# A change to a kernel

A Trainium2 kernel in raw Bass. Each change is traced through the code before it is run; then its result is given, and at the end why.

## The inputs

From the reference program:

~~~python
kernel_name = 'mk_flamingo_gated_d4_seqx_r8_0932b4'
~~~

The reference program's inputs, by name, type and shape:

~~~text
x: float32 [32, 56, 128]
ctx_1024: float32 [32, 1500, 128]
fside_1x16xSxS2_0: float32 [1, 16, 56, 1500]
mask_Bx1xSxS2_ik1: int32 [32, 1, 56, 1500]
mask_Bx1xSxS2_fk0: float32 [32, 1, 56, 1500]
g_xattn: float32 [4]
g_ffn: float32 [4]
L0_xattn_W_q: float32 [128, 128]
L0_xattn_b_q: float32 [128]
L0_xattn_W_k: float32 [128, 128]
L0_xattn_b_k: float32 [128]
L0_xattn_W_v: float32 [128, 128]
L0_xattn_b_v: float32 [128]
L0_xattn_W_o: float32 [128, 128]
L0_xattn_b_o: float32 [128]
L0_ffn_fast_b: float32 [16, 16]
L0_ffn_w_fc: float32 [512, 128]
L0_ffn_w_proj: float32 [128, 512]
L0_ffn_u: float32 [512, 16]
L0_ffn_v: float32 [16, 128]
L0_ffn_gate: float32 []
L1_xattn_w_q: float32 [128, 128]
L1_xattn_w_k: float32 [128, 128]
L1_xattn_w_v: float32 [128, 128]
L1_xattn_w_o: float32 [128, 128]
L1_ffn_gate_weight: float32 [8, 128]
L1_ffn_shared_gate_up: float32 [1876, 128]
L1_ffn_shared_down: float32 [128, 938]
L1_ffn_experts_gate_up: float32 [8, 1876, 128]
L1_ffn_experts_down: float32 [8, 128, 938]
L2_xattn_wq: float32 [128, 1024]
L2_xattn_wk: float32 [128, 1024]
L2_xattn_wv: float32 [128, 1024]
L2_xattn_wo: float32 [1024, 128]
L2_xattn_bo: float32 [128]
L2_xattn_w1: float32 [128, 512]
L2_xattn_b1: float32 [512]
L2_xattn_w2: float32 [512, 128]
L2_xattn_b2: float32 [128]
L2_xattn_ln1_g: float32 [128]
L2_xattn_ln1_b: float32 [128]
L2_xattn_ln2_g: float32 [128]
L2_xattn_ln2_b: float32 [128]
L2_ffn_router_w: float32 [8, 128]
L2_ffn_router_b: float32 [8]
L2_ffn_expert_weights: float32 [8, 128, 128]
L3_xattn_Wq: float32 [128, 128]
L3_xattn_bq: float32 [128]
L3_xattn_Wk: float32 [128, 128]
L3_xattn_bk: float32 [128]
L3_xattn_Wv: float32 [128, 128]
L3_xattn_bv: float32 [128]
L3_xattn_Wo: float32 [128, 128]
L3_xattn_bo: float32 [128]
L3_ffn_router_w: float32 [128, 8]
L3_ffn_router_b: float32 [8]
L3_ffn_expert_w: float32 [8, 128, 128]
L3_ffn_expert_b: float32 [8, 128]
~~~

## The kernel

This version passes the check below. Parts that the changes do not touch are left out, as marked.

~~~python
import itertools
import math
from contextlib import ExitStack
import numpy as np
import concourse.bass as bass
from concourse import mybir
F32 = mybir.dt.float32
I32 = mybir.dt.int32
BF16 = mybir.dt.bfloat16
ALU = mybir.AluOpType
ACT = mybir.ActivationFunctionType
AX = mybir.AxisListType
B, S, KEYS, D = 32, 56, 1500, 128
# ... lines 14 to 21 left out
THIRD = KEYS // 3
# ... lines 23 to 89 left out
def norm(nc, g, name, gate=None, out=None, twice=None, only_y=None, rows=None, twice_in=None):
    r = scope(nc, name)
    with r.ctx:
# ... lines 93 to 98 left out
        py = r.ps("py", [128, NQ, 512])
# ... lines 100 to 104 left out
        with nc.Block() as block:
# ... lines 106 to 158 left out
            def _(act):
                if out is not None:
                    return
                for rd in range(rounds):
                    act.wait_ge(var_ready, rd + 1)
                    act.activation(sd[:], sd[:], ACT.Sqrt).then_inc(sd_ready, 1)
                    for q in range(NQ):
# ... lines 166 to 170 left out
                        if not affine:
                            act.activation(g.xn_t[:, cols], px[:, q, 0:QUAD], ACT.Copy).then_inc(copied, 1)
# ... lines 173 to 190 left out
def turned_attention(nc, g, name, a, w, mode):
    r = scope(nc, name)
    add = mode == "add"
    with r.ctx:
# ... lines 195 to 203 left out
        k_parts = r.sb("k_parts", [D, 3, KEYS], BF16)
# ... lines 205 to 219 left out
        (wq_in, wkv_in, const_in, k_in_first, ones_ready, bias_ready, q_turned, q_ready, q_split, q_stored, q_in_even, q_in_odd, blocks_ready,
         ctx_in_even, ctx_in_odd, k_turned, high_ready, rest_ready, mid_ready, low_ready, k_stored, k_in_even, k_in_odd,
         v_turned, v_ready, mask_in_even, mask_in_odd, push_ready, scores_ready, logits_ready, neg_ready, dve_lowered, act_lowered,
         pt_ready, exp_ready, pv_ready, mixed_ready, sums_ready, inv_ready, inv_wide, attn_ready, y_ready, y_copied) = (
            r.sem(n) for n in (
                "wq_in", "wkv_in", "const_in", "k_in_first", "ones_ready", "bias_ready", "q_turned", "q_ready", "q_split", "q_stored", "q_in_even",
                "q_in_odd", "blocks_ready", "ctx_in_even", "ctx_in_odd", "k_turned", "high_ready", "rest_ready",
                "mid_ready", "low_ready", "k_stored", "k_in_even", "k_in_odd", "v_turned", "v_ready", "mask_in_even", "mask_in_odd",
# ... lines 228 to 245 left out
        with nc.Block() as block:
            @block.sync
            def _(sp):
# ... lines 249 to 260 left out
                def store_keys(n):
                    sp.wait_ge(low_ready, 3 * (n + 1))
                    sp.dma_start(a["k_scratch"][n % 2].rearrange("a f k -> f a k"), k_parts[:]).then_inc(k_stored, 16)
                def load_keys(n):
                    scratch = a["k_scratch"][n % 2]
                    sp.wait_ge(k_stored, 16 * (n + 1))
# ... lines 267 to 274 left out
                def load_first_keys():
                    sp.wait_ge(k_stored, 16)
# ... lines 277 to 310 left out
            def _(pool):
# ... lines 312 to 330 left out
                def split(n):
                    for i in range(3):
                        cols = slice(i * THIRD, (i + 1) * THIRD)
                        pool.wait_ge(rest_ready, 3 * n + i + 1)
                        wait(pool, k_stored, 16 * n)
                        pool.tensor_copy(k_parts[:, 1, cols], k_rest[:, cols]).then_inc(mid_ready, 1)
                        pool.wait_ge(mid_ready, 3 * n + i + 1)
                        pool.tensor_tensor(k_parts[:, 2, cols], k_rest[:, cols], k_parts[:, 1, cols],
# ... lines 339 to 487 left out
            def _(act):
# ... lines 489 to 493 left out
                def push(n, h):
                    act.wait_ge(mask_in[n % 2], (n // 2 + 1) * 32)
                    at = shift[:, n % 2, h * HALF:(h + 1) * HALF]
                    act.activation(at, at, ACT.Copy, scale=-1000000.0).then_inc(push_ready, 1)
                def keep(n, i):
                    act.wait_ge(k_turned, 3 * n + i + 1)
                    wait(act, k_stored, 16 * n)
                    act.activation(k_parts[:, 0, i * THIRD:(i + 1) * THIRD], bank(n, i)[:, 0:THIRD], ACT.Identity,
                                   bias=bk[:]).then_inc(high_ready, 1)
# ... lines 503 to 516 left out
                def mix(n):
                    act.wait_ge(pv_ready, 2 * n + 2)
                    wait(act, attn_ready, n)
                    act.activation(mixed[:], po[:, 0:2 * PAIR], ACT.Copy).then_inc(mixed_ready, 1)
# ... lines 521 to 524 left out
                for n in (0, 1):
                    for i in range(3):
                        keep(n, i)
                    for h in range(2 if add else 0):
                        push(n, h)
                for n in range(B):
                    for p in range(HP):
                        before = (n, p - 2) if p > 1 else (n - 1, p + HP - 2)
                        last = (n, p - 1) if p > 0 else (n - 1, HP - 1)
                        for t in range(3):
# ... lines 535 to 540 left out
                            if t == 1 and p < 3 and n + 2 < B:
                                keep(n + 2, p)
# ... lines 543 to 556 left out
            def _(dve):
                def keep(n, i):
                    cols = slice(i * THIRD, (i + 1) * THIRD)
                    dve.wait_ge(high_ready, 3 * n + i + 1)
                    if n == 0:
                        dve.wait_ge(q_ready, NQ)
                    wait(dve, low_ready, 3 * (n - 1) + i + 1)
                    dve.scalar_tensor_tensor(k_rest[:, cols], bank(n, i)[:, 0:THIRD], bk[:], k_parts[:, 0, cols],
                                             ALU.add, ALU.subtract).then_inc(rest_ready, 1)
# ... lines 566 to 610 left out
                for n in (0, 1):
                    for i in range(3):
                        if n == 0:
                            split_queries(i)
                        keep(n, i)
# ... lines 616 to 619 left out
                for n in range(B):
                    for p in range(HP):
                        last = (n, p - 1) if p > 0 else (n - 1, HP - 1)
                        shifted(n, p, 0)
                        if 0 < p < 4 and n + 2 < B:
                            keep(n + 2, p - 1)
# ... lines 626 to 641 left out
def masked_attention(nc, g, name, a, w):
    r = scope(nc, name)
    with r.ctx:
# ... lines 645 to 657 left out
        k_parts = r.sb("k_parts", [D, 2, 3, THIRD], BF16)
# ... lines 659 to 675 left out
        clean_k = (g.xn_t[:, 2 * THIRD:3 * THIRD], clean_late[:])
# ... lines 677 to 690 left out
        (x_away, wq_in, wkv_in, const_in, ones_ready, clean_steps, q_turned, q_ready, q_guarded, q_split, q_stored, q_in_even,
         q_in_odd, blocks_ready, ctx_in0, ctx_in1, ctx_in2, k_turned, raw_k_ready, rough_steps, rough_ready, k_ready,
         high_ready, rest_ready, mid_ready, low_ready, k_stored_even, k_stored_odd, k_in0, k_in1, k_in2, v_turned,
# ... lines 694 to 696 left out
         y_copied, y_stored) = (
            r.sem(n) for n in (
                "x_away", "wq_in", "wkv_in", "const_in", "ones_ready", "clean_steps", "q_turned", "q_ready", "q_guarded",
                "q_split", "q_stored", "q_in_even", "q_in_odd", "blocks_ready", "ctx_in0", "ctx_in1", "ctx_in2",
                "k_turned", "raw_k_ready", "rough_steps", "rough_ready", "k_ready", "high_ready", "rest_ready",
# ... lines 702 to 706 left out
        q_in, k_stored = (q_in_even, q_in_odd), (k_stored_even, k_stored_odd)
# ... lines 708 to 721 left out
        with nc.Block() as block:
            @block.sync
            def _(sp):
# ... lines 725 to 741 left out
                def store_keys(n, i):
                    at = 3 * n + i
                    sp.wait_ge(low_ready, at + 1)
                    sp.dma_start(a["k_scratch"][n % 2].rearrange("a f k -> f a k")[:, :, third(i)],
                                 k_parts[:, at % 2, :, :]).then_inc(k_stored[at % 2], 16)
                def load_keys(n, h, some):
                    at = 2 * n + h
                    if some[0] == 0 and h == 0:
                        for j in range(2):
                            done = 3 * n + 2 - j
                            sp.wait_ge(k_stored[done % 2], 16 * (done // 2 + 1))
# ... lines 753 to 825 left out
            def _(pool):
# ... lines 827 to 840 left out
                def guard(n, i):
                    done = 3 * (6 * n + i)
                    if i < 3:
                        pool.wait_ge(raw_k_ready, 3 * n + i + 1)
                        wait(pool, low_ready, 3 * n + i - 1)
                        raw, to = raw_k[:, (3 * n + i) % 2, :], clean_k[(3 * n + i) % 2]
# ... lines 847 to 863 left out
                def split(n, i):
                    at = 3 * n + i
                    pool.wait_ge(rest_ready, at + 1)
                    pool.tensor_copy(k_parts[:, at % 2, 1, :], clean_k[at % 2]).then_inc(mid_ready, 1)
                    pool.wait_ge(mid_ready, at + 1)
                    pool.tensor_tensor(k_parts[:, at % 2, 2, :], clean_k[at % 2], k_parts[:, at % 2, 1, :],
# ... lines 870 to 969 left out
                        if grp == 0:
                            wait(pe, share_used, n)
                    for c in chunks:
                        for j in range(4):
                            p = 4 * grp + j
                            last = pe.matmul(po[32 * j:32 * j + 32, grp * PAIR:(grp + 1) * PAIR],
                                             v[:, n % 3, c, V1 * p:V1 * p + 32],
                                             probs_t[0:KC, (n * HP + p) % PV_RING, c, :],
                                             start=(c == 0), stop=(c == CH - 1))
                    if chunks[-1] == CH - 1:
                        last.then_inc(pv_ready, 1)
                def weigh_masked(n, grp):
                    if grp == 0:
                        pe.wait_ge(out_t_ready, n + 1)
                    for c in range(CH):
                        for j in range(4):
                            p = 4 * grp + j
                            last = pe.matmul(po[32 * j:32 * j + 32, 2 * PAIR + grp * S:2 * PAIR + (grp + 1) * S],
                                             v[:, n % 3, c, V1 * p:V1 * p + 32], out_t[:, c, :],
                                             start=(c == 0), stop=(c == CH - 1))
                    if grp == 1:
                        last.then_inc(out_ready, 1)
                pe.wait_ge(wkv_in, nsecond)
                pe.wait_ge(q_ready, NQ)
                pe.wait_ge(ones_ready, 2)
                for n in (0, 1):
                    for i in range(3):
                        keys(n, i)
                    for i in range(3):
                        values(n, i)
                FIRST, SECOND = range(0, CH // 2), range(CH // 2, CH)
                for n in range(B):
                    for p in range(HP):
                        prior = (n, p - 2) if p > 1 else (n - 1, p + HP - 2)
                        some = prior[0] >= 0
                        score(n, p, 0)
                        if some:
                            turn(*prior, 0)
                        score(n, p, 1)
                        if some:
                            turn(*prior, 1)
                        if p < 3 and n + 2 < B:
                            keys(n + 2, p)
                        if 3 <= p < 6 and n + 2 < B:
                            values(n + 2, p - 3)
                        if p == 6 and n > 0:
                            sums(n - 1)
                        if some:
                            turn(*prior, 2)
                        if p in (0, 1) and n > 0:
                            weigh_masked(n - 1, p)
                        if p in (2, 3) and n > 0:
                            weigh(n - 1, 1, FIRST if p == 2 else SECOND)
                        if p == 5 and n > 0:
                            widen(n - 1)
                        if p in (6, 7):
                            weigh(n, 0, FIRST if p == 6 else SECOND)
                        if p == 7 and n > 0:
                            out(n - 1)
                for p in (HP - 2, HP - 1):
                    for t in range(3):
                        turn(B - 1, p, t)
                for grp in range(2):
                    weigh_masked(B - 1, grp)
                weigh(B - 1, 1, FIRST)
                weigh(B - 1, 1, SECOND)
                widen(B - 1)
                sums(B - 1)
                out(B - 1)
            @block.scalar
            def _(act):
                act.wait_ge(ones_ready, 2)
                for q in range(NQ):
                    act.wait_ge(q_turned, q + 1)
                    act.activation(q_raw[:, q * QUAD:(q + 1) * QUAD], scores[q // 2][:, q % 2, 0:QUAD], ACT.Identity,
                                   bias=bq[:], scale=scale).then_inc(q_ready, 1)
                def keep(n, i):
                    at = 3 * n + i
                    act.wait_ge(k_turned, at + 1)
                    if at == 0:
# ... lines 1050 to 1055 stand in the diff
                    some = logits[at % 3][:, h * HALF:(h + 1) * HALF]
                    act.activation(some, some, ACT.Identity, bias=neg_top[:, n % 2, p:p + 1]).then_inc(lowered, 1)
                def exp(n, p, t):
                    at = n * HP + p
                    if at == 0 and t == 0:
                        act.wait_ge(q_stored, 16)
                    if t == 0:
                        done = at - PV_RING
                        if done >= 0:
                            act.wait_ge(pv_ready, done // 4 + 1)
                    act.wait_ge(pt_ready, 3 * at + t + 1)
                    act.activation(probs_t[0:KC, at % PV_RING, 4 * t:4 * t + 4, :],
                                   pt[(3 * at + t) % 2][0:KC, 0:QUAD].rearrange("p (c q) -> p c q", c=4),
                                   ACT.Exp).then_inc(exp_ready, 1)
                def count(n):
                    act.wait_ge(masked_ready, 3 * n + 3)
                    act.activation(masked[:, n % 2, :], masked[:, n % 2, :], ACT.Copy,
                                   accum_out=counted[:, n % 2:n % 2 + 1]).then_inc(counted_ready, 1)
                def weigh_share(n):
                    act.wait_ge(share_arg, n + 1)
                    act.activation(share[:], share[:], ACT.Exp).then_inc(share_ready, 1)
                def mix(n):
                    act.wait_ge(pv_ready, 2 * n + 2)
                    act.wait_ge(out_ready, n + 1)
                    wait(act, attn_ready, n)
                    act.activation(mixed[:], po[:, 0:2 * PAIR], ACT.Copy)
                    act.activation(out_sum[:], po[:, 2 * PAIR:3 * PAIR], ACT.Copy).then_inc(po_read, 1)
                def finish(n):
                    act.wait_ge(y_ready, n + 1)
                    wait(act, y_stored, 16 * n)
                    act.activation(y_now, side[:, 0:S], ACT.Identity, bias=bo[:]).then_inc(y_copied, 1)
                for i in range(3):
                    keep(0, i)
                count(0)
                for i in range(3):
                    keep(1, i)
                for n in range(B):
                    for p in range(HP):
                        prior = (n, p - 2) if p > 1 else (n - 1, p + HP - 2)
                        last = (n, p - 1) if p > 0 else (n - 1, HP - 1)
                        if p == 0 and n > 1:
                            finish(n - 2)
                        for t in range(3):
                            if prior[0] >= 0:
                                exp(*prior, t)
                            if t < 2 and last[0] >= 0:
# ... lines 1102 to 1107 stand in the diff
                            mix(n - 1)
                        if p == 5 and n + 1 < B:
                            count(n + 1)
                finish(B - 2)
                for h in range(2):
                    lower(B - 1, HP - 1, h)
                for p in (HP - 2, HP - 1):
                    for t in range(3):
                        exp(B - 1, p, t)
                weigh_share(B - 1)
                mix(B - 1)
                finish(B - 1)
            @block.vector
            def _(dve):
                def clean_queries():
                    limit = -MASKED * scale
                    dve.wait_ge(q_ready, NQ)
                    dve.tensor_scalar(q_good, q_raw[:], 0.0, 0.0, ALU.mult, ALU.is_equal).then_inc(q_guarded, 1)
                    dve.tensor_scalar(q_below, q_raw[:], 0.0, -limit, ALU.min, ALU.max).then_inc(q_guarded, 1)
                    dve.tensor_scalar(q_t, q_raw[:], 0.0, limit, ALU.max, ALU.min).then_inc(q_guarded, 1)
                    dve.wait_ge(q_guarded, 3)
                    dve.tensor_tensor(q_t, q_t, q_below, ALU.add).then_inc(q_guarded, 1)
                    dve.wait_ge(q_guarded, 4)
                    dve.copy_predicated(q_t, q_good, q_raw[:]).then_inc(q_guarded, 1)
                    dve.wait_ge(q_guarded, Q_CLEAN)
                    dve.tensor_copy(q_parts[:, 0, :], q_t).then_inc(q_split, 1)
                    dve.wait_ge(q_split, 1)
                    dve.tensor_tensor(q_t, q_t, q_parts[:, 0, :], ALU.subtract).then_inc(q_split, 1)
                    dve.wait_ge(q_split, 2)
                    dve.tensor_copy(q_parts[:, 1, :], q_t).then_inc(q_split, 1)
                    dve.wait_ge(q_split, 3)
                    dve.tensor_tensor(q_parts[:, 2, :], q_t, q_parts[:, 1, :], ALU.subtract).then_inc(q_split, 1)
                def clean_bias(p):
                    at, low = bias[:, p, :], logits[p % 2]
                    dve.wait_ge(bias_in[p], 16)
                    dve.tensor_scalar(low, at, 0.0, MASKED, ALU.min, ALU.max).then_inc(clean_steps, 1)
                    dve.wait_ge(clean_steps, 3 * p + 1)
                    dve.tensor_scalar(at, at, 0.0, -MASKED, ALU.max, ALU.min).then_inc(clean_steps, 1)
                    dve.wait_ge(clean_steps, 3 * p + 2)
                    dve.tensor_tensor(at, at, low, ALU.add).then_inc(clean_steps, 1)
                    dve.wait_ge(clean_steps, 3 * p + 3)
                def mark(n, i):
                    dve.wait_ge(mask_loaded, 32 * (3 * n + i + 1))
                    if n > 1:
                        dve.wait_ge(scores_ready, 2 * HP * (n - 1))
                    dve.tensor_scalar(masked[:, n % 2, third(i)], mask_in[:], 0.0, None,
                                      ALU.is_equal).then_inc(masked_ready, 1)
                def mark_t(n):
                    dve.wait_ge(mask_t_in, 16 * (n + 1))
                    dve.tensor_scalar(out_t[:], out_t[:].bitcast(I32), 0.0, None, ALU.is_equal).then_inc(out_t_ready, 1)
                def finite(n, i):
                    at = 6 * n + i
                    if i < 3:
                        dve.wait_ge(raw_k_ready, 3 * n + i + 1)
                        wait(dve, v_ready if i < 2 else k_ready, 3 * n + (i - 1, i - 1, 1)[i])
                        raw, where = raw_k[:, (3 * n + i) % 2, :], good[:, at % 2, 0:THIRD]
                    else:
                        dve.wait_ge(raw_v_ready, 3 * n + i - 2)
                        dve.wait_ge(k_ready if i < 5 else v_ready, 3 * n + (i - 1 if i < 5 else 1))
                        raw, where = raw_v[:, (3 * n + i) % 2, :], good[0:KC, at % 2, :]
                    dve.tensor_scalar(where, raw, 0.0, 0.0, ALU.mult, ALU.is_equal).then_inc(good_ready, 1)
                def take_keys(n, i):
                    at = 3 * n + i
                    dve.wait_ge(rough_ready, 6 * n + i + 1 - (3 if n > 1 else 0))
# ... lines 1172 to 1181 stand in the diff
                def keep_values(n, b):
                    dve.wait_ge(v_turned, 3 * n + b + 1)
                    if n == 0:
                        dve.wait_ge(q_guarded, Q_CLEAN)
                    wait(dve, v_ready, 3 * n + b - 1)
                    dve.tensor_tensor(as_v(raw_v[:, (3 * n + b + 3) % 2, :]), as_v(side[0:KC, :]),
                                      bv[0:KC, :].rearrange("p (h e) -> p h e", e=2 * DH).unsqueeze(1).broadcast_to(
                                          (KC, 4, HP, 2 * DH)), ALU.add).then_inc(raw_v_ready, 1)
                def guard_values(n, b):
                    done = 3 * (6 * n + b + 3)
                    raw, to = as_v(raw_v[:, (3 * n + b + 3) % 2, :]), v_columns(n, b)
                    low = as_v(q_below[0:KC, 0:512])
                    dve.wait_ge(raw_v_ready, 3 * n + b + 1)
                    dve.wait_ge(rough_steps, done)
                    dve.tensor_scalar(low, raw, 0.0, MASKED, ALU.min, ALU.max).then_inc(rough_steps, 1)
                    dve.tensor_scalar(to, raw, 0.0, -MASKED, ALU.max, ALU.min).then_inc(rough_steps, 1)
                    dve.wait_ge(rough_steps, done + 2)
                    dve.tensor_tensor(to, to, low, ALU.add).then_inc(rough_steps, 1)
                def take_values(n, b):
                    if n == 1:
                        dve.wait_ge(rough_steps, 3 * (6 * n + b + 4))
                    else:
                        dve.wait_ge(rough_ready, 6 * n + b + 4 - (3 if n > 1 else 0))
                    dve.wait_ge(good_ready, 6 * n + b + 4)
                    dve.copy_predicated(v_columns(n, b), as_v(good[0:KC, (6 * n + b + 3) % 2, :]),
                                        as_v(raw_v[:, (3 * n + b + 3) % 2, :])).then_inc(v_ready, 1)
# ... lines 1208 to 1213 stand in the diff
                    at = floor[:, n % 2:n % 2 + 1]
                    dve.wait_ge(counted_ready, n + 1)
                    dve.tensor_scalar(at, counted[:, n % 2:n % 2 + 1], 0.5, LOW, ALU.is_lt, ALU.mult).then_inc(floor_steps, 1)
                    dve.wait_ge(floor_steps, 2 * n + 1)
                    dve.tensor_scalar(at, at, MASKED, None, ALU.add).then_inc(floor_steps, 1)
                def shifted(n, p, h):
                    at = n * HP + p
                    dve.wait_ge(scores_ready, 2 * at + h + 1)
                    if h == 0:
                        wait(dve, pt_ready, 3 * (at - 2))
                        if p == 0:
                            dve.wait_ge(floor_steps, 2 * n + 2)
                    cols = slice(h * HALF, (h + 1) * HALF)
                    dve.tensor_tensor_reduce(
                        out=logits[at % 3][:, cols].rearrange("p (b k) -> p b k", b=2), in0=scores[h][0:PAIR, :, 0:QTR],
                        in1=bias[:, p, cols].rearrange("p (b k) -> p b k", b=2),
                        scale=1.0, scalar=floor[:, n % 2:n % 2 + 1], op0=ALU.add, op1=ALU.max,
                        accum_out=tops[:, n % 2, p, h:h + 1]).then_inc(logits_ready, 1)
                def negate(n, p):
                    dve.wait_ge(logits_ready, 2 * (n * HP + p) + 2)
                    dve.tensor_scalar(neg_top[:, n % 2, p:p + 1], tops[:, n % 2, p, 0:1], tops[:, n % 2, p, 1:2], -1.0,
                                      ALU.max, ALU.mult).then_inc(neg_ready, 1)
                def share_of(n):
                    dve.wait_ge(neg_ready, (n + 1) * HP)
                    wait(dve, share_wide, n)
                    dve.tensor_scalar(share[:], neg_top[:, n % 2, :], MASKED, 0.0, ALU.add, ALU.min).then_inc(share_arg, 1)
                def add_masked(n):
                    dve.wait_ge(share_wide, n + 1)
                    wait(dve, y_ready, n)
                    wide = po[:, 0:2 * PAIR].rearrange("p (g i s) -> p g i s", g=2, i=2)
                    dve.tensor_tensor(attn.rearrange("p (g i s) -> p g i s", g=2, i=2), wide,
                                      out_sum[:].rearrange("p (g s) -> p g s", g=2).unsqueeze(2).broadcast_to(
                                          (128, 2, 2, S)), ALU.mult).then_inc(share_used, 1)
                    dve.wait_ge(share_used, n + 1)
                    dve.tensor_tensor(mixed[:], mixed[:], attn, ALU.add).then_inc(mixed_ready, 1)
                def normalise(n):
                    dve.wait_ge(sums_ready, n + 1)
                    dve.reciprocal(attn, side[:, 0:2 * PAIR]).then_inc(attn_steps, 1)
                    dve.wait_ge(attn_steps, 3 * n + 1)
                    dve.tensor_tensor(attn, mixed[:], attn, ALU.mult).then_inc(attn_steps, 1)
                    dve.wait_ge(attn_steps, 3 * n + 2)
                    dve.tensor_tensor(mixed[:].bitcast(I32), attn, attn, ALU.not_equal).then_inc(attn_steps, 1)
                    dve.wait_ge(attn_steps, 3 * n + 3)
                    dve.copy_predicated(attn, mixed[:].bitcast(I32),
                                        zero[:].broadcast_to((128, 2 * PAIR))).then_inc(attn_ready, 1)
                dve.wait_ge(ones_ready, 2)
                clean_queries()
                for n in (0, 1):
                    for i in range(3):
                        finite(n, i)
                        if n == 0:
                            clean_bias(i)
                        take(n, i)
                    for b in range(3):
                        keep_values(n, b)
                        finite(n, b + 3)
                        if n == 0:
                            clean_bias(b + 3)
                        else:
                            guard_values(n, b)
                        take(n, b + 3)
                    if n == 0:
                        mark(0, 0)
                        clean_bias(6)
                        mark(0, 1)
                        clean_bias(7)
                        mark(0, 2)
                        floors(0)
                for n in range(B):
                    for p in range(HP):
                        shifted(n, p, 0)
                        if p > 1 and n + 2 < B:
                            take(n + 2, p - 2)
                        if 0 < p < 7 and n + 2 < B:
                            finite(n + 2, p - 1)
                        if p in (0, 2, 4) and n + 1 < B:
                            mark(n + 1, p // 2)
# ... lines 1291 to 1296 stand in the diff
                            share_of(n - 1)
                        if p == 5 and n > 0:
                            add_masked(n - 1)
                        if p == 6 and n > 0:
                            normalise(n - 1)
                        if p == 7 and n + 1 < B:
                            floors(n + 1)
                        negate(n, p)
                share_of(B - 1)
                add_masked(B - 1)
                normalise(B - 1)
def hidden_layer(nc, r, block, src, up, down, chunks, rows, act_fn, put, psum, extra=None):
    up_ready, raw_free, h_ready, down_ready, y_used = (
        r.sem(n) for n in ("up_ready", "raw_free", "h_ready", "down_ready", "y_used"))
    h = r.sb("h", [rows, 2, QUAD])
    pu = [psum("pu0", [128, 512]), psum("pu1", [128, 512])]
    py = [psum("py0", [128, 512]), psum("py1", [128, 512])]
    items = [(q, k) for q in range(NQ) for k in range(chunks)]
    @block.tensor
    def _(pe):
        def add_down(i):
            q, k = items[i]
            pe.wait_ge(h_ready, i + 1)
            if k == 0:
                wait(pe, y_used, q - 1)
            pe.matmul(py[q % 2][:, 0:QUAD], down(k), h[:, i % 2, :], start=(k == 0),
                      stop=(k == chunks - 1)).then_inc(down_ready, 1)
        if extra is not None:
            extra["tensor"](pe)
        for i, (q, k) in enumerate(items):
            wait(pe, h_ready, i - 1)
            last = pe.matmul(pu[i % 2][0:rows, 0:QUAD], up(k), src[:, q * QUAD:(q + 1) * QUAD],
                             start=True, stop=extra is None)
            if extra is not None:
                last = extra["add"](pe, pu[i % 2][0:rows, 0:QUAD], q, k)
            last.then_inc(up_ready, 1)
            if i:
                add_down(i - 1)
        add_down(len(items) - 1)
    @block.scalar
    def _(act):
        if extra is not None:
            extra["scalar"](act)
        for i, (q, k) in enumerate(items):
            act.wait_ge(up_ready, i + 1)
            wait(act, down_ready, i - 1)
            act_fn(act, h[:, i % 2, :], pu[i % 2][0:rows, 0:QUAD], k, i, raw_free, h_ready).then_inc(h_ready, 1)
    @block.vector
    def _(dve):
        if extra is not None:
            extra["vector"](dve)
        for q in range(NQ):
            dve.wait_ge(down_ready, (q + 1) * chunks)
            put(dve, q, py[q % 2][:, 0:QUAD]).then_inc(y_used, 1)
def ternary(dve, chain, w, r, name, rows, cols):
    scale, half, neg = (r.sb(f"{name}_{n}", [128, rows]) for n in ("scale", "half", "neg"))
    below, tern = r.sb(f"{name}_below", [128, cols]), r.sb(f"{name}_tern", [128, cols])
    chain(dve.tensor_reduce(scale[:], w[:], AX.X, ALU.add, apply_absolute_value=True))
    chain(dve.tensor_scalar(scale[:], scale[:], 1.0 / cols, 1e-5, ALU.mult, ALU.max))
    chain(dve.tensor_scalar(half[:], scale[:], 0.5, None, ALU.mult))
    chain(dve.tensor_scalar(neg[:], scale[:], -0.5, None, ALU.mult))
    for i in range(rows):
        wi = w[:, i, :]
        chain(dve.tensor_scalar(below[:], wi, neg[:, i:i + 1], None, ALU.is_lt))
        chain(dve.scalar_tensor_tensor(tern[:], wi, half[:, i:i + 1], below[:], ALU.is_gt, ALU.subtract))
        chain(dve.tensor_tensor(tern[:], tern[:], wi, ALU.subtract))
        chain(dve.tensor_tensor(wi, wi, tern[:], ALU.add))
        chain(dve.tensor_scalar(wi, wi, scale[:, i:i + 1], None, ALU.mult))
def fetch(nc, pairs, landed):
    with nc.Block() as block:
        @block.sync
        def _(sp):
            for dst, src in pairs:
                sp.dma_start(dst, src).then_inc(landed, 16)
def ffn0(nc, g, a, ahead):
    r = scope(nc, "ffn0")
    FC, RANK = 4, 16
    with r.ctx:
        w_fc, w_proj = r.sb("w_fc", [128, FC, D]), r.sb("w_proj", [128, 1, FC * D])
        fc_t, proj_t = r.sb("fc_t", [D, FC, 128]), r.sb("proj_t", [128, FC, D])
# ... lines 1377 to 1411 left out
        def scalar(act):
            act.wait_ge(loaded, 16 * len(loads))
            for i, dst in ((0, fc_t), (1, proj_t)):
                act.wait_ge(w_turned, i + 1)
                act.activation(dst[:].rearrange("p k f -> p (k f)"), pw[i][:], ACT.Copy).then_inc(w_copied, 1)
            for q in range(NQ):
                act.wait_ge(low_ready, q + 1)
                act.activation(low[:, q * QUAD:(q + 1) * QUAD], pl[q % 2][0:RANK, 0:QUAD],
                               ACT.Copy).then_inc(low_copied, 1)
            for q in range(NQ):
                act.wait_ge(mid_ready, q + 1)
                act.activation(mid[:, q * QUAD:(q + 1) * QUAD], pl[q % 2][0:RANK, 0:QUAD], ACT.Copy,
# ... lines 1424 to 1446 left out
def mixture(nc, g, name, a, w_router, b_router, weigh, w_experts, gate, b_experts, ahead):
    r = scope(nc, name)
    with r.ctx:
# ... lines 1450 to 1470 left out
        py = [r.ps(f"py{i}", [128, 2, 512]) for i in range(3)]
        with nc.Block() as block:
# ... lines 1473 to 1503 left out
            def _(act):
# ... lines 1505 to 1507 left out
                for i, t in enumerate(ACT_TILES):
                    act.wait_ge(y_ready, t + 1)
                    wait(act, halved, i - 1)
                    for e in range(E):
                        last = act.activation(parts[:, i % 2, e, :], values(t)[:, e, :], ACT.Copy, scale=cw[:, t, e:e + 1])
                    last.then_inc(parts_ready, 1)
                if b_experts is not None:
                    for q in range(NQ):
                        act.wait_ge(turned, q + 1)
                        act.activation(cw_t[:, q * QUAD:(q + 1) * QUAD], pb[0:E, 0:QUAD], ACT.Copy).then_inc(cw_t_ready, 1)
# ... lines 1518 to 1595 left out
        steps_at, before = r.sb("steps_at", [PAIR, STEPS1]), r.sb("before", [PAIR, E, E])
# ... lines 1597 to 1703 left out
def ffn1(nc, g, a):
    r = scope(nc, "ffn1")
    with r.ctx:
# ... lines 1707 to 1720 left out
        pg, pu, py = ([r.ps(f"{n}{i}", [128, 512]) for i in range(2)] for n in ("pg", "pu", "py"))
# ... lines 1722 to 1738 left out
        with nc.Block() as block:
# ... lines 1740 to 1834 left out
            def _(act):
                def bring(c):
                    act.wait_ge(turned, c + 1)
                    act.activation(rows_t[:, c % 2, 0:size(c) * BLK], pt[:, 0:size(c) * BLK],
                                   ACT.Copy).then_inc(rows_ready, 1)
                def take(u):
                    kind, n = units[u]
                    act.wait_ge(down_ready, done(u))
                    if kind == "quad":
                        act.activation(total[:, 4 * n:4 * n + 4, :].rearrange("p t d -> p (t d)"), py[u % 2][0:PAIR, :],
                                       ACT.Copy).then_inc(taken, 1)
                    else:
                        wait(act, block_out[n % 4], 16 * (n // 4))
                        act.activation(rows_out[:, n % 4, :], py[u % 2][:, 0:D], ACT.Copy).then_inc(taken, 1)
# ... lines 1849 to 1892 left out
def attention2(nc, g, a, ahead):
    whole = scope(nc, "attn2")
    INNER, HW = H2 * DH2, 512
    with whole.ctx:
# ... lines 1897 to 1915 left out
        (held, const_in, ctx_even, ctx_odd, steps, var_ready, root_ctx, scale_ready, raw_ready, scaled, cn_ready, c_turned, c_copied, k_ready,
         sq_ready, ss_ready, root_ready, clipped, kn_ready, summed, gram_low, gram_high, state_ready, state_copied,
         q_copied, y_ready, y_copied) = (whole.sem(n) for n in (
             "held", "const_in", "ctx_even", "ctx_odd", "steps", "var_ready", "root_ctx", "scale_ready", "raw_ready", "scaled", "cn_ready", "c_turned",
             "c_copied", "k_ready", "sq_ready", "ss_ready", "root_ready", "clipped", "kn_ready", "summed", "gram_low",
# ... lines 1921 to 1971 left out
        with r.ctx:
# ... lines 1973 to 1977 left out
            with nc.Block() as block:
# ... lines 1979 to 2010 left out
                def _(act):
                    context_root(act, 0)
                    context_normed(act, 0, 0, range(CH))
                    for half in range(2):
                        act.wait_ge(vo_ready, half + 1)
                        act.activation(w_vo[:, 8 * half:8 * half + 8, :].rearrange("p h d -> p (h d)"),
                                       pq[half][:].rearrange("p a b -> p (a b)"), ACT.Copy).then_inc(vo_copied, 1)
                    def copy(t):
                        act.wait_ge(q_turned, t + 1)
                        act.activation(q_t[:, 0:4, t * PAIR:(t + 1) * PAIR],
                                       pt[t % 2][:, 0, 0:QUAD].rearrange("p (a b) -> p a b", a=4),
                                       ACT.Copy).then_inc(act_copied, 1)
# ... lines 2023 to 2058 left out
        with r.ctx:
# ... lines 2060 to 2064 left out
            with nc.Block() as block:
# ... lines 2066 to 2083 left out
                def _(pe):
# ... lines 2085 to 2090 left out
                    def keys(n, c):
# ... lines 2092 to 2097 left out
                        last.then_inc(k_ready, 1)
# ... lines 2099 to 2148 left out
                def _(act):
                    def turned(n, c):
                        i = n * CH + c
                        act.wait_ge(c_turned, i + 1)
                        wait(act, k_ready, i - 1)
                        act.activation(cn_t[:, c % 2, :], pt[:, 0:KC], ACT.Copy).then_inc(c_copied, 1)
                    def tail(n, c):
                        if c == 1:
                            act.wait_ge(summed, (n + 1) * CH)
                            wait(act, state_ready, 2 * n)
                            act.activation(gram[:, 0:HW], pg[:, 0, :], ACT.Copy).then_inc(gram_low, 1)
                            act.activation(gram[:, HW:INNER], pg[:, 1, :], ACT.Copy).then_inc(gram_high, 1)
                        if c in (3, 5):
# ... lines 2162 to 2164 left out
                            act.activation(state[:, 4 * hf:4 * hf + 4, :].rearrange("p a d -> p (a d)"), pz[:],
                                           ACT.Copy).then_inc(state_copied, 1)
# ... lines 2167 to 2171 left out
                    def body(n, j, half):
                        for c in range(CH):
                            i = n * CH + c
                            act.wait_ge(k_ready, i + 1)
# ... lines 2176 to 2263 left out
        at, row = 32 * j + 1 + DH * i, (4 * grp + j) * 2 * DH + DH * i
# ... lines 2265 to 2379 left out
~~~

## The check

Each version is built for the chip and then run in the instruction-level simulator with its race detector on. The run must end, and the outputs must be finite and agree with the reference within bounds. A version can fail by a data race, a semaphore race, a deadlock, NaN or inf, wrong values, a read of memory that it has not written, or a refusal by the build. The simulator fills memory that was never written with NaN and refuses most reads of bytes that still belong to an earlier tile.

## Change 1, to the kernel above

~~~diff
--- before.py
+++ after.py
@@ -1050,6 +1050,12 @@
                         act.wait_ge(q_ready, NQ)
                     wait(act, k_ready, at - 1)
                     act.activation(raw_k[:, at % 2, :], side[:, 0:THIRD], ACT.Identity, bias=bk[:]).then_inc(raw_k_ready, 1)
+                def high(n, i):
+                    at = 3 * n + i
+                    act.wait_ge(k_ready, at + 1)
+                    if at > 1:
+                        act.wait_ge(k_stored[at % 2], 16 * (at // 2))
+                    act.activation(k_parts[:, at % 2, 0, :], clean_k[at % 2], ACT.Copy).then_inc(high_ready, 1)
                 def lower(n, p, h):
                     at = n * HP + p
                     act.wait_ge(neg_ready, at + 1)
@@ -1102,6 +1108,8 @@
                                 lower(*last, t)
                             if t == 1 and p < 3 and n + 2 < B:
                                 keep(n + 2, p)
+                            if t == 1 and 2 <= p < 5 and n + 2 < B:
+                                high(n + 2, p - 2)
                         if p == 1 and n > 0:
                             weigh_share(n - 1)
                         if p == 4 and n > 0:
@@ -1172,10 +1180,14 @@
                     dve.wait_ge(good_ready, 6 * n + i + 1)
                     dve.copy_predicated(clean_k[at % 2], good[:, (6 * n + i) % 2, 0:THIRD],
                                         raw_k[:, at % 2, :]).then_inc(k_ready, 1)
+                def high(n, i):
+                    at = 3 * n + i
                     dve.wait_ge(k_ready, at + 1)
                     if at > 1:
                         dve.wait_ge(k_stored[at % 2], 16 * (at // 2))
                     dve.tensor_copy(k_parts[:, at % 2, 0, :], clean_k[at % 2]).then_inc(high_ready, 1)
+                def rest(n, i):
+                    at = 3 * n + i
                     dve.wait_ge(high_ready, at + 1)
                     dve.tensor_tensor(clean_k[at % 2], clean_k[at % 2], k_parts[:, at % 2, 0, :],
                                       ALU.subtract).then_inc(rest_ready, 1)
@@ -1208,6 +1220,9 @@
                 def take(n, i):
                     if i < 3:
                         take_keys(n, i)
+                        if n < 2:
+                            high(n, i)
+                            rest(n, i)
                     else:
                         take_values(n, i - 3)
                 def floors(n):
@@ -1291,6 +1306,8 @@
                         if p == 5:
                             mark_t(n)
                         shifted(n, p, 1)
+                        if 2 <= p < 5 and n + 2 < B:
+                            rest(n + 2, p - 2)
                         if 3 <= p < 6 and n + 2 < B:
                             keep_values(n + 2, p - 3)
                         if p == 0 and n > 0:
~~~

### Trace

1. The diff, in order.
 - Hunk 1 (ACT): new `high(n, i)`. It waits on `k_ready` and `k_stored[at % 2]`, reads `clean_k[at % 2]`, writes `k_parts[:, at % 2, 0, :]` and increments `high_ready`.
 - Hunk 2 (ACT loop): `high(n + 2, p - 2)` at `t == 1`, p = 2, 3, 4, after `lower` and `keep`.
 - Hunk 3 (DVE): the tail of `take_keys` becomes `high` and `rest`, with the same statements.
 - Hunk 4 (DVE): `take` calls both only for n < 2.
 - Hunk 5 (DVE loop): `rest(n + 2, p - 2)` after `shifted(n, p, 1)`, p = 2, 3, 4.

2. Are the calls counted right? For n = 0, 1 DVE runs high and rest for at = 0..5. In the main loop n = 0 gives batch 2, at = 6, 7, 8 at p = 2, 3, 4. The middle trip n = 15 gives batch 17, at = 51, 52, 53. The last is n = 29, batch 31, at = 93, 94, 95. ACT's `high` and DVE's `rest` share the guard `n + 2 < B`, and DVE's `take(n + 2, p - 2)` covers i = 0, 1, 2 at those same p. Each third has exactly one high and one rest, so `high_ready` ends at 96.

3. `high_ready` now has two incrementing engines. Can a wait be met by the wrong increment? DVE supplies counts 1..6. ACT's first increment, at = 6, follows `act.wait_ge(k_ready, at + 1)`, that is 7. The seventh `k_ready` comes from the `copy_predicated` of batch 2. DVE issues it after `rest(1, 2)`, which waited `high_ready` >= 6. So all six DVE increments have landed before ACT adds the seventh. From there only ACT increments, one per third in order. A wait for at + 1 can be met only by third at's copy. No ambiguity remains.

4. Is the new read of `clean_k` ordered after its writers? The guard writes the rough value, then `copy_predicated(...).then_inc(k_ready, 1)` patches it. ACT waits for that completion, k_ready >= 7 for at = 6 and >= 96 for at = 95. The in-place writer afterwards is `rest`, behind `dve.wait_ge(high_ready, at + 1)`, and the increment sits on the ACT copy itself. The Trainium skill's PSUM page says an increment attached to an engine instruction fires on completion, so ACT's read has finished. Ordered on both sides.

5. `rest` is now later. Can something overwrite `clean_k[at % 2]` in between? The next writer of that slot is third at + 2's guard. It holds `wait(pool, low_ready, 3 * n + i - 1)`: for third 8 that is low_ready >= 7, so split(6) is finished. The split waits for `rest_ready` 7, and rest waits for high. The guard of third 7 uses the other slot. DVE's `finite`, between take and rest, writes only `good`. The longer life of the slot is covered by the chain.

6. Is the `k_parts` slot free when ACT writes it? For at = 6 the even slot was last stored for at = 4, and stores 0, 2, 4 make 48. The line waits `16 * (6 // 2)` = 48. For at = 95, odd, 47 earlier stores give 752 = 16 * 47. The store of at cannot start until low_ready at + 1, hence after this copy, so no later DMA can fill the count early. The earlier readers of part 0, rest(at - 2) and the DMA itself, precede that k_stored. Exact.

7. Is the operand legal? An ACT Copy from an SBUF tile to a bf16 SBUF tile on 128 partitions of 500 columns; `rest` subtracts what was really written, so any difference in rounding goes into the later parts. No PSUM is touched.

8. Can ACT and DVE block each other? At (n, 2): ACT runs exp(n,0,0), lower(n,1,0), exp(n,0,1), lower(n,1,1), keep(n+2,2), high(n+2,0).
 - The lowers need negate(n,1), finished at DVE's p = 1.
 - The exps need turns of (n,0), lowered at ACT's p = 1.
 - keep(n+2,2) needs k_ready >= 3(n+2)+1, the take that high also needs. DVE issues it after shifted(n,2,0) and before rest. That shifted needs pt_ready 3(8n), the turns of (n-1,7), made at PE's p = 1.
 - shifted(n,2,1) needs the second score of (n,2); PE issues it before keys(n+2,2).
 No arrow runs from take back to rest.

9. At p = 3, high(n+2,1) needs take(n+2,1), whose guard needs split(n+1,2), long past. `finite(n+2,2)` sits between take and rest and needs raw_k_ready from keep(n+2,2), which ACT issued at p = 2. rest(n+2,1) precedes keep_values(n+2,0), and PE's values(n+2,1) waits only at p = 4, after turn(n,2,1). At p = 4, high(n+2,2) needs the store of (n+2,0): rest at p = 2, then split, then the DMA. DVE had rested at p = 2 already. exp(n,2,1) needs PE's turn(n,2,1), which comes ahead of values(n+2,1). This closes too.

10. Could `mark(n + 1, 1)` at p = 2, standing between take and rest, wait for a mask load queued behind `store_keys(n + 2, 0)`? mark(n+1,0) at p = 0 lets that load go early, but the SP issue order is left out. The pool order around guard and split is left out as well. The printed waits require split(n+2,0) before guard(n+2,2), and rest at p = 2 supplies that before take(n+2,2) at p = 4. No printed line closes a cycle.

11. After the last trip: n = 30 and 31 skip take, high and rest alike, so no wait is left without its increment. For n < 2 the order take, high, rest is the old one, so the preload keeps its sequence, and take_values gains nothing.

12. Weighing. The riskiest access is ACT's read of `clean_k` against DVE's in-place subtract; `dve.wait_ge(high_ready, at + 1)` closes it, and `act.wait_ge(k_ready, at + 1)` closes the other side. The mixed incrementers of `high_ready` are ordered through `k_ready`. The remaining doubt is a queue order in left-out lines. The forecast is that the version passes.

Verdict before the run: it passes the check (chance of passing: 86 in 100).

### Result

The version passed the check. It also gave the right result on a Trainium2 chip.

## Why change 1 passed

A near version deadlocked:

~~~text
DeadlockException: Deadlock detected!
simulate(): machine quiescent with 9 timeline(s) still parked — deadlock:
  Core 0: DVE waits for ACT, ACT waits for DVE.
  The program has branches, so an instruction said to be still to come may never run.
  Core 0: DVE is stuck at I-22731 (TensorScalarPtr, kernel.py:1232): attn0_counted_ready (Sem145) is 0 and must be >= 1. ACT I-18867 (Activation, kernel.py:1078) would add 1, but comes 8 instructions after I-18855, where ACT is stuck; 31 more instructions would add to it.
[cut]
~~~

From that version to this one:

~~~diff
--- before.py
+++ after.py
@@ -1091,17 +1091,9 @@
                     wait(act, y_stored, 16 * n)
                     act.activation(y_now, side[:, 0:S], ACT.Identity, bias=bo[:]).then_inc(y_copied, 1)
-                keep(0, 0)
-                keep(0, 1)
-                high(0, 0)
-                keep(0, 2)
-                high(0, 1)
-                high(0, 2)
-                keep(1, 0)
-                keep(1, 1)
-                high(1, 0)
-                keep(1, 2)
-                high(1, 1)
-                high(1, 2)
+                for i in range(3):
+                    keep(0, i)
                 count(0)
+                for i in range(3):
+                    keep(1, i)
                 for n in range(B):
                     for p in range(HP):
@@ -1189,4 +1181,10 @@
                     dve.copy_predicated(clean_k[at % 2], good[:, (6 * n + i) % 2, 0:THIRD],
                                         raw_k[:, at % 2, :]).then_inc(k_ready, 1)
+                def high(n, i):
+                    at = 3 * n + i
+                    dve.wait_ge(k_ready, at + 1)
+                    if at > 1:
+                        dve.wait_ge(k_stored[at % 2], 16 * (at // 2))
+                    dve.tensor_copy(k_parts[:, at % 2, 0, :], clean_k[at % 2]).then_inc(high_ready, 1)
                 def rest(n, i):
                     at = 3 * n + i
@@ -1224,4 +1222,5 @@
                         take_keys(n, i)
                         if n < 2:
+                            high(n, i)
                             rest(n, i)
                     else:
~~~

It holds because, on the printed lines, neither engine's queue puts an increment behind a wait that depends on it. The easiest place to break is the start-up, where DVE finishes batch 0, runs `floors(0)`, and only then takes batch 1. `floors(0)` holds `dve.wait_ge(counted_ready, n + 1)`, that is 1, which ACT's `count(0)` is the first to supply.

The near version put the batch 1 `high` calls on ACT before `count(0)`. `high(1, 0)` waits for `k_ready` 4, and the fourth increment comes from DVE's `take(1, 0)`, behind `floors(0)`. The message shows DVE stuck with `attn0_counted_ready` at 0, and I-18867, which would add 1, 8 instructions behind I-18855 where ACT is stuck. That ACT stands at `high(1, 0)` is likely; the printed part does not name its wait. `keep(1, 2)`, also ahead of `count(0)` there, needs `k_ready` 4 as well.

Here `count(0)` follows `keep(0, i)` and precedes `keep(1, i)`, and `if n < 2:` keeps the early `high` calls on DVE. `count(0)` needs `masked_ready` 3, which the `mark(0, ...)` calls give before `floors(0)`.

The rule, from the code and the message: each engine stops at its first unmet wait, so an increment must not sit behind a wait that depends on it.

In the main loop `dve.wait_ge(high_ready, at + 1)` orders ACT's read before DVE's in-place subtract.

The trace in hindsight. Step 11 decided the start-up: for n < 2 the order take, high, rest is unchanged, so ACT gains no wait before `count(0)`. It did not trace `count(0)` against `floors(0)`, the pair in the near version's message. Steps 3 to 6 closed the data and semaphore order; 48 and 752 recount correctly. Steps 8 and 9 closed the ACT and DVE cycle on printed lines, but what PE's `values` waits for is left out. Step 10 rested on left-out SP and Pool order; the simulator run settles that no deadlock arises there in that run. The chip run gave the right result by its own report.

To carry over. When a step moves to another engine's queue, check the start-up as well as the main loop: for each wait added, see whether an increment the other engine needs first, here `count(0)` for `floors(0)`, stands behind it.
